# A change to a kernel

A Trainium2 kernel in Tile for eight cores. Each change is traced through the code before it is run; then its result is given, and at the end why.

## The inputs

From the reference program:

~~~python
kernel_name = 'mk_decoder_postln_d1_seqx_r8_868f24'
~~~

The reference program's inputs, by name, type and shape, before any split over the cores:

~~~text
x: bfloat16 [128, 64, 128]
ctx_1024: bfloat16 [128, 64, 128]
L0_attn_q_proj: bfloat16 [128, 128]
L0_attn_k_proj: bfloat16 [128, 128]
L0_attn_v_proj: bfloat16 [128, 128]
L0_attn_o_proj: bfloat16 [128, 128]
L0_xattn_W_Q: bfloat16 [16, 128, 8]
L0_xattn_W_K: bfloat16 [16, 128, 8]
L0_xattn_W_V: bfloat16 [16, 128, 8]
L0_xattn_g_w: bfloat16 [128, 128]
L0_xattn_g_b: bfloat16 [128]
L0_xattn_out_w: bfloat16 [128, 128]
L0_xattn_out_b: bfloat16 [128]
L0_ffn_expert_sel: bfloat16 [32, 128]
L0_ffn_keys: bfloat16 [32, 128, 64]
L0_ffn_values: bfloat16 [32, 64, 128]
~~~

## The kernel

This version passes the check below. Parts that the changes do not touch are left out, as marked.

~~~python
import numpy as np
import ml_dtypes
from concourse import mybir
F32 = mybir.dt.float32
BF = mybir.dt.bfloat16
I32 = mybir.dt.int32
A = mybir.AluOpType
AF = mybir.ActivationFunctionType
X = mybir.AxisListType.X
S, T = 64, 1024
G1 = 512
N1 = T // G1
T1 = G1 // 128
GT = 256
NG = T // GT
TG = GT // 128
BIG = 1e30
# ... lines 18 to 24 stand in the diff
def _consts():
    p = np.arange(128)
    head = p // 8
    blk = np.zeros((128, 32))
    blk[p, head] = 1.0
    msk4 = (head[:, None] % 4 == np.arange(4)[None, :]).astype(np.float64)
    dsel = np.zeros((128, 4, 32))
    for j in range(4):
        dsel[:, j, 8 * j : 8 * j + 8] = 1.0
    r = p % 64
    s = np.tile(np.arange(64), 2)
    lt = np.where(s[None, :] > r[:, None], -BIG, 0.0)
    ln = np.where(r[:, None] > s[None, :], -BIG, 0.0)
    caus = (np.arange(64)[None, :] >= r[:, None]).astype(np.float64)
    groups = (
        dict(ident=np.eye(128), blk=blk, msk4=msk4, lt=lt, dsel=dsel.reshape(128, 128)),
        dict(cmat=np.eye(128) - 1.0 / 128, bones8=(head[:, None] == head[None, :]) / 8.0,
             ones128=np.full((128, 128), 1.0 / 128), ln=ln, caus=caus),
    )
    off, packed = {}, []
    for i, names in enumerate(groups):
# ... lines 46 to 49 left out
        packed.append(np.concatenate(list(names.values()), 1).astype(ml_dtypes.bfloat16))
    e = p % 8
    base = (np.arange(0, 8, 2, dtype=np.float32) + 0.4 * 8) / (1.4 * 8)
    power = np.arange(-32, 32, dtype=np.float32) / 512.0
    scale = base[None, :] ** power[:, None]
# ... lines 55 to 59 left out
    for sgn in (1, -1):
        sc = scale[:, e // 2].T if sgn == 1 else 1.0 / scale[:, e // 2].T
        dec = gam[head][:, None].astype(np.float64) ** (sgn * n[None, :])
        tabs.append(np.cos(ang)[:, e // 2].T * sc * dec)
        tabs.append(np.sin(ang)[:, e // 2].T * sc * dec)
    return packed, off, np.concatenate(tabs, 1).astype(np.float32)
def kernel(tc, ins, outs):
    nc = tc.nc
    mm = nc.tensor.matmul
    packed, off, cf_np = _consts()
    cb_d = [nc.inline_tensor(v, name=f"constb{i}") for i, v in enumerate(packed)]
    cf_d = nc.inline_tensor(cf_np, name="constf")
    out = outs[0]
    with tc.sbuf_pool(name="per", bufs=1) as per, tc.sbuf_pool(name="sb", bufs=2) as sb:
        def tile(shape, dt, name):
            return per.tile(shape, dt, name=name)
        nc.scalar.preload_act_table_set("natural_log_exp_and_others")
        x_tok = [tile([128, T1, 128], BF, f"x_tok{g}") for g in range(N1)]
        c_tok = [tile([128, T1, 128], BF, f"c_tok{g}") for g in range(N1)]
        cb = [tile([128, v.shape[1]], BF, f"cb{i}") for i, v in enumerate(packed)]
        cf = tile([128, 4, 64], F32, "cf")
        wts = {k: tile([128, 128], BF, f"w_{k}") for k in ("q", "k", "v", "o", "g", "ow")}
        names = dict(q="L0_attn_q_proj", k="L0_attn_k_proj", v="L0_attn_v_proj", o="L0_attn_o_proj",
                     g="L0_xattn_g_w", ow="L0_xattn_out_w")
        w2 = {k: tile([128, 16, 8], BF, f"w2{k}") for k in "KVQ"}
        gb = tile([128, 1], BF, "gb")
        ob = tile([128, 1], BF, "ob")
        sel = tile([32, 128], BF, "sel")
        keys = tile([128, 32, 64], BF, "keys")
        vals = tile([128, 16, 128], BF, "vals")
        def tok(d, g):
            return d[:, :, :].flatten().rearrange("(g p t d) -> g p t d", g=N1, p=128, t=T1)[g]
# ... lines 92 to 95 left out
        ld(out=wts["q"][:], in_=ins[names["q"]][:, :])
        la(out=wts["k"][:], in_=ins[names["k"]][:, :])
        for g in range(1, N1):
            ld(out=x_tok[g][:], in_=tok(ins["x"], g))
        la(out=wts["v"][:], in_=ins[names["v"]][:, :])
        for g in range(N1):
            ld(out=c_tok[g][:], in_=tok(ins["ctx_1024"], g))
        for k in "KVQ":
            ld(out=w2[k][:], in_=ins[f"L0_xattn_W_{k}"][:, :, :].rearrange("h d e -> d h e"))
        ld(out=cf[:], in_=cf_d[:, :].rearrange("p (a b) -> p a b", a=4))
        ld(out=cb[1][:], in_=cb_d[1][:, :])
        for k in ("o", "g", "ow"):
            ld(out=wts[k][:], in_=ins[names[k]][:, :])
        ld(out=gb[:], in_=ins["L0_xattn_g_b"][:].unsqueeze(1))
        ld(out=ob[:], in_=ins["L0_xattn_out_b"][:].unsqueeze(1))
        ld(out=sel[:], in_=ins["L0_ffn_expert_sel"][:, :])
        ld(out=keys[:], in_=ins["L0_ffn_keys"][:, :, :].rearrange("e d f -> d e f"))
        ld(out=vals[:], in_=ins["L0_ffn_values"][:, :, :].rearrange("e (a c) v -> (e a) c v", a=4))
        def C(k):
            i, o, n = off[k]
            return cb[i][:, o : o + n]
        ident = C("ident")
        dsel = C("dsel").rearrange("p (j c) -> p j c", j=4)
        caus = C("caus")
        eps = tile([128, 1], F32, "eps")
        nc.vector.memset(eps[:], 1e-5)
        ones_row = tile([1, GT], BF, "ones_row")
        nc.vector.memset(ones_row[:], 1.0)
        ones_blk = tile([128, 128], BF, "ones_blk")
        nc.vector.memset(ones_blk[:], 1.0)
        vexp1 = tile([128, 32, 160], BF, "vexp1")
        vexp2 = tile([128, 32, 160], BF, "vexp2")
        nc.vector.memset(vexp1[:], 0.0)
        nc.gpsimd.memset(vexp2[:], 0.0)
        mskf = tile([128, 4], F32, "mskf")
        nc.vector.tensor_copy(mskf[:], C("msk4"))
        def bf_groups(name):
            return [tile([128, G1], BF, f"{name}{g}") for g in range(N1)]
# ... lines 134 to 143 stand in the diff
                              reason="all four row groups start together")
        def blocks(vexp, tg, j):
            return vexp[:, tg, 32 * j : 32 * j + 32]
        def put_vexp(copy, vexp, g, p):
            o = vexp[:, g * T1 * 4 : (g + 1) * T1 * 4].rearrange("p a (j c) -> p a j c", c=40)[:, :, :, 0:8]
            copy(o, p[:].rearrange("p (a j d) -> p a j d", j=4, d=8))
        def rot(o, p, tab):
# ... lines 151 to 159 stand in the diff
                for t in range(T1):
                    mm(p[:, t:G1:T1], tok_tile[:, t], ident, start=t == 0, stop=True, skip_group_check=True)
            def token_major(p, src, w):
                for t in range(T1):
                    mm(p[:, t * 128 : (t + 1) * 128], src[:, t * 128 : (t + 1) * 128], w, start=t == 0, stop=True, skip_group_check=True)
# ... lines 165 to 177 stand in the diff
                    nc.vector.tensor_tensor(sq[:], src[g][:], src[g][:], A.mult)
# ... lines 179 to 184 stand in the diff
                nc.vector.tensor_tensor(prod[:], nqk[:, 0], nqk[:, 1], A.mult)
                bmax = sb.tile([128, 1], F32, name="bmax")
# ... lines 187 to 208 stand in the diff
                            half = slice(64 * h, 64 * h + 64)
                            mm(psc[:, h], C("lt")[half], ident[half, half].unsqueeze(1).broadcast_to([64, 8, 64]),
                               start=True, stop=False, tile_position=(64 * h, 0), skip_group_check=True)
                        for tl in range(2):
                            for b in range(2):
                                for h in range(2):
                                    gg = 2 * g2 + h
                                    rows = slice(32 * gg, 32 * gg + 32)
                                    c0 = (pair * 2 + tl) * 128 + b * 64
# ... lines 218 to 224 stand in the diff
                            for den in range(2):
                                for b in range(2):
# ... lines 227 to 489 stand in the diff
        for t in range(8):
            g, tl = t // T1, t % T1
            psc = pp.tile([128, 4, 512], F32, name="pscx", tag="a")
            for gg in range(4):
                mm(psc[:, gg, 0:256], C("ln")[0:64], C("ident")[0:64, 0:64].unsqueeze(1).broadcast_to([64, 4, 64]),
                   start=True, stop=False, tile_position=(0, 0), skip_group_check=True)
            for b in range(2):
                for gg in range(4):
                    for j in range(4):
                        rows = slice(32 * gg, 32 * gg + 32)
                        c0 = tl * 128 + b * 64
                        mm(psc[64 * b : 64 * b + 64, gg, j * 64 : (j + 1) * 64], qexp[g][rows, j, c0 : c0 + 64], kT[g][rows, c0 : c0 + 64],
                           start=False, stop=True, tile_position=(32 * gg, 64 * b), skip_group_check=True)
            sc = psc[:, :, 0:256].rearrange("p g (j s) -> p g j s", s=64)
            m = sb.tile([128, 4, 4], F32, name="mx")
            nc.vector.tensor_reduce(m[:], sc, X, A.max)
            P = sb.tile([128, 4, 4, 64], F32, name="Px")
            nc.vector.tensor_tensor(P[:], sc, m[:].unsqueeze(3).broadcast_to([128, 4, 4, 64]), A.subtract)
            nc.scalar.activation(P[:], P[:], AF.Exp, scale=SCALE)
            den = sb.tile([128, 4, 4], F32, name="denx")
            nc.vector.tensor_reduce(den[:], P[:], X, A.add)
            nc.vector.reciprocal(den[:], den[:])
            Pb = sb.tile([128, 4, 4, 64], BF, name="Pbx")
            nc.vector.tensor_tensor(Pb[:], P[:], den[:].unsqueeze(3).broadcast_to([128, 4, 4, 64]), A.mult)
            PT = sb.tile([128, 16, 64], BF, name="PTx")
            ppt = pp.tile([128, 2, 2, 512], F32, name="pptx", tag="b")
            for b in range(2):
                rows = slice(64 * b, 64 * b + 64)
                for h in range(16):
                    mm(ppt[rows, b, h // 8, (h % 8) * 64 : (h % 8 + 1) * 64], Pb[rows, h // 4, h % 4], C("ident")[rows, rows],
                       start=True, stop=True, tile_position=(64 * b, 64 * b), skip_group_check=True)
                nc.vector.tensor_copy(PT[rows].rearrange("p (a h) n -> p a (h n)", a=2), ppt[rows, b])
            pav = pp.tile([128, 2, 512], F32, name="pavx", tag="a")
            for j in range(4):
                for b in range(2):
                    for gg in range(4):
                        rows = slice(64 * b, 64 * b + 64)
                        mm(pav[32 * gg : 32 * gg + 32, b, 0:64], blocks(vexp1, t * 4 + gg, j)[rows], PT[rows, gg * 4 + j],
                           start=j == 0, stop=j == 3, tile_position=(64 * b, 32 * gg), skip_group_check=True)
            nc.vector.tensor_copy(attnT[g][:, tl * 128 : (tl + 1) * 128].rearrange("p (b n) -> p b n", n=64), pav[:, :, 0:64])
~~~

## The check

Each version is built for the chip and then run in the instruction-level simulator with its race detector on. The run must end, and the outputs must be finite and agree with the reference within bounds. A version can fail by a data race, a semaphore race, a deadlock, NaN or inf, wrong values, a read of memory that it has not written, or a refusal by the build. The simulator fills memory that was never written with NaN and refuses most reads of bytes that still belong to an earlier tile. Tile gives a tile its slot at its first write; tiles of one tag take their slots in the order in which the code first writes them, while other ready work may be reordered; a deadlock over slots is found when the kernel is built.

## Change 1, to the kernel above

~~~diff
--- before.py
+++ after.py
@@ -18,7 +18,7 @@
 SCALE = float(1.0 / np.sqrt(8.0))
 SAFE = 40.0
 FFN_KINDS = (("PD", "PD", "PP", "PD"), ("PD", "SP", "PD", "SP"))
-STAGGER = 5.0
+GROUP_AT = (13.0, 15.0, 20.0, 22.0)
 def input_shard_spec():
     ax = ("core_a", "core_b", "hbm")
     return {"x": (ax, None, None), "ctx_1024": (ax, None, None)}
@@ -134,10 +134,14 @@
         xT, cT, qT, kT, k2, attnT = (bf_groups(n) for n in ("xT", "cT", "qT", "kT", "k2", "attnT"))
         qexp = [tile([128, 4, G1], BF, f"qexp{g}") for g in range(N1)]
         k2exp = [tile([128, 4, G1], BF, f"k2exp{g}") for g in range(N1)]
-        wT = {k: tile([128, 128], BF, f"wT_{k}") for k in ("q", "k", "v", "o", "g", "ow", "q2r", "k2r", "v2c")}
+        wT = {k: tile([128, 128], BF, f"wT_{k}") for k in ("o", "g", "ow", "q2r", "k2r", "v2c")}
+        wqkv = tile([128, 3, 128], BF, "wqkv")
+        wT.update({k: wqkv[:, i] for i, k in enumerate("qkv")})
         obr = tile([1, 128], BF, "obr")
         selT = tile([128, 32], BF, "selT")
         bad = tile([1, 1], I32, "bad")
+        okf = tile([128, 1], F32, "okf")
+        okf_all = tile([128, 8, 1], F32, "okf_all")
         sc_ok = [tile([128, 1], F32, f"sc_ok{g}") for g in range(N1)]
         def behind(inst, last):
             tc.add_manual_dep(inst.ins, last.ins.name, mybir.DependencyInfo(mybir.DependencyClass.Sync, mybir.DependencyReason.DATA),
@@ -151,9 +155,194 @@
             w = o.shape[-1]
             nc.vector.tensor_tensor(o.rearrange("p (b n) -> p b n", n=64), p.rearrange("p (b n) -> p b n", n=64),
                                     tab.unsqueeze(1).broadcast_to([128, w // 64, 64]), A.mult)
-        with tc.psum_pool(name="ps1", bufs=1) as pp:
-            def bank(tag="b", bufs=2):
-                return pp.tile([128, 512], F32, name=tag, tag=tag, bufs=bufs)
+        every = [tile([128, 8, GT], BF, f"every{g}") for g in range(NG)]
+        yo = [tile([128, TG, 128], BF, f"yo{g}") for g in range(NG)]
+        def rsqrt(sb, name, p):
+            l = sb.tile([128, GT], F32, name="lnv", bufs=4)
+            nc.scalar.activation(l[:], p, AF.Ln, bias=eps[:])
+            r = sb.tile([128, GT], F32, name=name, bufs=4)
+            nc.scalar.activation(r[:], l[:], AF.Exp, scale=-0.5)
+            return r
+        def norm(sb, pz, y):
+            sq = sb.tile([128, GT], BF, name="sq", bufs=4)
+            nc.scalar.activation(sq[:], pz[:, :GT], AF.Square)
+            yield 0.5
+            mm(pz[:, GT : 2 * GT], C("ones128"), sq[:], start=True, stop=True, skip_group_check=True)
+            r = rsqrt(sb, "rstd", pz[:, GT : 2 * GT])
+            yield 1.2
+            nc.vector.tensor_tensor(y[:], pz[:, :GT], r[:], A.mult)
+            yield 0.5
+        def group(g, sb, bank, wide, cc, sem):
+            g1, base = g // (G1 // GT), g % (G1 // GT) * GT
+            cols = slice(base, base + GT)
+            pz = bank()
+            mm(pz[:, :GT], wT["o"][:], attnT[g1][:, cols], start=True, stop=False, skip_group_check=True)
+            mm(pz[:, :GT], C("cmat"), xT[g1][:, cols], start=False, stop=True, skip_group_check=True)
+            yield 0.5
+            y1 = sb.tile([128, GT], BF, name="y1", bufs=4)
+            yield from norm(sb, pz, y1)
+            p = bank()
+            mm(p[:, :GT], w2["Q"][:].rearrange("p h e -> p (h e)"), y1[:], start=True, stop=True, skip_group_check=True)
+            mm(p[:, GT:], wT["q2r"][:], y1[:], start=False, stop=True, skip_group_check=True)
+            qcs = sb.tile([128, 2, GT], BF, name="qcs", bufs=4)
+            nc.vector.tensor_tensor(qcs[:].rearrange("p i (b n) -> p i b n", n=64), p[:].rearrange("p (i b n) -> p i b n", i=2, n=64),
+                                    cf[:, 0:2].unsqueeze(2).broadcast_to([128, 2, GT // 64, 64]), A.mult)
+            q = sb.tile([128, GT], BF, name="q", bufs=4)
+            nc.vector.tensor_tensor(q[:], qcs[:, 0], qcs[:, 1], A.add)
+            yield 1.2
+            pg = bank()
+            mm(pg[:, :GT], wT["g"][:], y1[:], start=True, stop=True)
+            hg = sb.tile([128, GT], BF, name="hg", bufs=4)
+            nc.vector.tensor_scalar(hg[:], pg[:, :GT], gb[:], None, A.add)
+            hc = sb.tile([128, GT], F32, name="hc", bufs=4)
+            nc.vector.tensor_scalar_max(hc[:], hg[:], -44.0)
+            u = sb.tile([128, GT], F32, name="u", bufs=4)
+            nc.scalar.activation(u[:], hc[:], AF.Exp, scale=-1.0)
+            nc.scalar.activation(u[:], u[:], AF.Ln, bias=1.0)
+            sg = sb.tile([128, GT], BF, name="sg", bufs=4)
+            nc.scalar.activation(sg[:], u[:], AF.Exp, scale=-1.0)
+            wgt = sb.tile([128, GT], BF, name="wgt", bufs=4)
+            nc.vector.tensor_tensor(wgt[:], hg[:], sg[:], A.mult)
+            sim = sb.tile([128, 4, 512], BF, name="sim")
+            for g2 in range(2):
+                psc = wide()
+                for tl in range(2):
+                    for j in range(4):
+                        for b in range(2):
+                            for h in range(2):
+                                gg = 2 * g2 + h
+                                rows = slice(32 * gg, 32 * gg + 32)
+                                c0 = tl * 128 + b * 64
+                                mm(psc[64 * b : 64 * b + 64, h, (tl * 4 + j) * 64 : (tl * 4 + j + 1) * 64],
+                                   k2exp[g1][rows, j, base + c0 : base + c0 + 64], q[rows, c0 : c0 + 64],
+                                   start=True, stop=True, tile_position=(32 * gg, 64 * b), skip_group_check=True)
+                last = nc.vector.tensor_tensor(sim[:, 2 * g2 : 2 * g2 + 2].rearrange("p h (a n) -> p (h a) n", n=64),
+                                               psc[:].rearrange("p h (a n) -> p (h a) n", n=64),
+                                               caus.unsqueeze(1).broadcast_to([128, 16, 64]), A.mult)
+                yield 1.8
+            pret = wide()
+            for t in range(TG):
+                for j in range(4):
+                    for b in range(2):
+                        for gg in range(4):
+                            rows = slice(64 * b, 64 * b + 64)
+                            o = mm(pret[32 * gg : 32 * gg + 32, b, t * 64 : (t + 1) * 64],
+                                   blocks(vexp2, (g * TG + t) * 4 + gg, j)[rows], sim[rows, gg, (t * 4 + j) * 64 : (t * 4 + j + 1) * 64],
+                                   start=j == 0, stop=j == 3, tile_position=(64 * b, 32 * gg), skip_group_check=True)
+                            if gg < 2:
+                                behind(o, last)
+            ret = pret[:, :, 0 : GT // 2].rearrange("p b (t n) -> p t b n", n=64)
+            def tbn(a):
+                return a[:].rearrange("p (t b n) -> p t b n", b=2, n=64)
+            sq = sb.tile([128, GT], BF, name="sq", bufs=4)
+            nc.scalar.activation(tbn(sq), ret, AF.Square)
+            yield 1.0
+            mm(pret[:, 0, GT:], C("bones8"), sq[:], start=True, stop=True, skip_group_check=True)
+            r = rsqrt(sb, "rgn", pret[:, 0, GT:])
+            yield 1.2
+            rn = sb.tile([128, GT], BF, name="rn", bufs=4)
+            nc.vector.tensor_tensor(tbn(rn), ret, tbn(r), A.mult)
+            wr = sb.tile([128, GT], BF, name="wr", bufs=4)
+            nc.vector.tensor_tensor(wr[:], rn[:], wgt[:], A.mult)
+            yield 0.8
+            pz = bank()
+            mm(pz[:, :GT], wT["ow"][:], wr[:], start=True, stop=False, skip_group_check=True)
+            mm(pz[:, :GT], C("cmat"), y1[:], start=False, stop=False, skip_group_check=True)
+            mm(pz[:, :GT], obr[:], ones_row[:, :GT], start=False, stop=True, skip_group_check=True)
+            yield 0.5
+            y2 = sb.tile([128, GT], BF, name="y2", bufs=4)
+            yield from norm(sb, pz, y2)
+            pl = bank()
+            for t in range(TG):
+                mm(pl[:, t * 32 : (t + 1) * 32], y2[:, t * 128 : (t + 1) * 128], selT[:], start=t == 0, stop=True, skip_group_check=True)
+            lg = sb.tile([128, TG, 32], F32, name="lg", bufs=4)
+            nc.vector.tensor_scalar_max(lg[:].rearrange("p t e -> p (t e)"), pl[:, : TG * 32], -44.0)
+            gt_ = sb.tile([128, TG, 32], F32, name="gt", bufs=4)
+            nc.scalar.activation(gt_[:], lg[:], AF.Exp, scale=-1.0)
+            nc.scalar.activation(gt_[:], gt_[:], AF.Ln, bias=1.0)
+            nc.scalar.activation(gt_[:], gt_[:], AF.Exp, scale=-1.0)
+            yield 1.2
+            m8 = sb.tile([128, TG, 8], F32, name="m8", bufs=4)
+            gr = sb.tile([128, TG, 32], F32, name="gr", bufs=4)
+            for t in range(TG):
+                nc.vector.max(m8[:, t], gt_[:, t])
+            nc.vector.memset(m8[:, :, 4:8], -1.0)
+            for t in range(TG):
+                nc.vector.match_replace(gr[:, t], m8[:, t], gt_[:, t], 0.0)
+            gate = sb.tile([128, TG, 32, 4], BF, name="gate", bufs=4)
+            nc.vector.tensor_tensor(gate[:], gt_[:].unsqueeze(3).broadcast_to([128, TG, 32, 4]),
+                                    gr[:].unsqueeze(3).broadcast_to([128, TG, 32, 4]), A.subtract)
+            yield 1.2
+            pgb = bank()
+            for d in range(2):
+                for t in range(TG):
+                    mm(pgb[:, d * GT + t * 128 : d * GT + (t + 1) * 128], gate[:, t].rearrange("p e r -> p (e r)"), ident,
+                       start=d + t == 0, stop=True, skip_group_check=True)
+            gbc = sb.tile([128, 512], BF, name="gbc", bufs=4)
+            nc.scalar.copy(gbc[:], pgb[:])
+            yield 0.8
+            po = bank()
+            for t in range(TG):
+                mm(po[:, t * 128 : (t + 1) * 128], y2[:, t:GT:TG], ident, start=t == 0, stop=False, skip_group_check=True)
+            kf = keys[:].rearrange("p e f -> p (e f)").rearrange("p (m c) -> p m c", c=16)
+            for c4 in range(4):
+                kind = FFN_KINDS[g == NG - 1][c4]
+                ph = wide()
+                for i in range(4):
+                    mm(ph[:, i // 2, i % 2 * GT : (i % 2 + 1) * GT], kf[:, :, 4 * c4 + i], y2[:], start=i % 2 == 0, stop=True, skip_group_check=True)
+                hh = sb.tile([128, 2, 512], BF, name="hh", bufs=4)
+                hr = sb.tile([128, 2, 512], BF, name="hr", bufs=4)
+                relu = [i for i in range(2) if kind[i] != "S"]
+                if relu:
+                    part = slice(relu[0], relu[-1] + 1)
+                    nc.scalar.activation(hr[:, part], ph[:, part], AF.Relu)
+                for i in range(2):
+                    if kind[i] == "S":
+                        nc.vector.scalar_tensor_tensor(hh[:, i], ph[:, i], 0.0, gbc[:], A.max, A.mult)
+                    else:
+                        (nc.vector if kind[i] == "D" else nc.gpsimd).tensor_tensor(hh[:, i], hr[:, i], gbc[:], A.mult)
+                for i in sorted(range(4), key=lambda i: kind[i // 2] == "P"):
+                    for t in range(TG):
+                        mm(po[:, t * 128 : (t + 1) * 128], hh[:, i // 2, i % 2 * GT + t : (i % 2 + 1) * GT : TG], vals[:, 4 * c4 + i],
+                           start=False, stop=False, skip_group_check=True)
+                yield 1.6
+            st = sb.tile([128, TG, 6], F32, name="bnst", bufs=4)
+            mv = sb.tile([128, TG, 2], F32, name="mv", bufs=4)
+            rs = sb.tile([128, TG], F32, name="rs3", bufs=4)
+            for t in range(TG):
+                nc.vector.bn_stats(st[:, t], po[:, t * 128 : (t + 1) * 128])
+            for t in range(TG):
+                nc.vector.bn_aggr(mv[:, t], st[:, t])
+            nc.scalar.activation(rs[:], mv[:, :, 1], AF.Ln, bias=eps[:])
+            nc.scalar.activation(rs[:], rs[:], AF.Exp, scale=-0.5)
+            for t in range(TG):
+                nc.vector.tensor_scalar(yo[g][:, t], po[:, t * 128 : (t + 1) * 128], mv[:, t, 0:1], rs[:, t : t + 1], A.subtract, A.mult)
+            inc = cc.remote_dma_broadcast_einops(every[g][:], yo[g][:].rearrange("p t d -> p (t d)"), remote_sem=sem, repeat="R p f -> S p R f")
+            cc.wait_inc(sem, inc, acquire=[every[g][:]])
+            nc.sync.dma_start(out=out[:, :, :].flatten().rearrange("(r g p f) -> g p r f", r=8, g=NG, p=128)[g], in_=every[g][:])
+        def interleave(streams):
+            live = [(at, i, steps) for i, (at, steps) in enumerate(streams)]
+            while live:
+                live.sort(key=lambda e: e[:2])
+                at, i, steps = live.pop(0)
+                dur = next(steps, None)
+                if dur is not None:
+                    live.append((at + dur, i, steps))
+        def chain(*steps):
+            for s in steps:
+                yield from s
+        def first_weights():
+            pw = bank()
+            for i, k in enumerate("qkv"):
+                mm(pw[:, i * 128 : (i + 1) * 128], wts[k][:], ident, start=i == 0, stop=True, skip_group_check=True)
+            nc.vector.tensor_copy(wqkv[:], pw[:, 0:384].rearrange("p (i c) -> p i c", i=3))
+            yield 0.5
+        groups8 = [list(range(8))]
+        flat = [e[:] for e in every]
+        with tc.psum_pool(name="ps", bufs=1) as pp, \
+             tc.collective(replica_groups=groups8, shared_outs=flat + [okf_all[:]], sems=NG + 1) as cc:
+            def bank():
+                return pp.tile([128, 512], F32, name="m", tag="m", bufs=4)
             def wide():
                 return pp.tile([128, 2, 512], F32, name="w", tag="w", bufs=2)
             def transposed(p, tok_tile):
@@ -165,13 +354,14 @@
             def qk(g):
                 p = bank()
                 transposed(p, x_tok[g])
-                nc.vector.tensor_copy(xT[g][:], p[:])
+                nc.scalar.copy(xT[g][:], p[:])
+                yield 0.5
                 pqk = wide()
-                pq, pk = pqk[:, 0], pqk[:, 1]
-                mm(pq, wT["q"][:], xT[g][:], start=True, stop=True)
-                mm(pk, wT["k"][:], xT[g][:], start=True, stop=True)
-                nc.scalar.copy(qT[g][:], pq)
-                nc.scalar.copy(kT[g][:], pk)
+                for i, k in enumerate("qk"):
+                    mm(pqk[:, i], wT[k], xT[g][:], start=True, stop=True)
+                nc.scalar.copy(qT[g][:], pqk[:, 0])
+                nc.vector.tensor_copy(kT[g][:], pqk[:, 1])
+                yield 1.0
                 pn = bank()
                 for i, src in enumerate((qT, kT)):
                     sq = sb.tile([128, G1], BF, name="sqb", bufs=4)
@@ -179,6 +369,12 @@
                     for t in range(T1):
                         mm(pn[32 * t : 32 * t + 32, i * 128 : (i + 1) * 128], C("blk"), sq[:, t * 128 : (t + 1) * 128],
                            start=True, stop=True, tile_position=(0, 32 * t), skip_group_check=True)
+                for j in range(4):
+                    if j < 2:
+                        nc.scalar.activation(qexp[g][:, j], pqk[:, 0], AF.Copy, scale=mskf[:, j : j + 1])
+                    else:
+                        nc.vector.tensor_scalar_mul(qexp[g][:, j], qT[g][:], mskf[:, j : j + 1])
+                yield 0.5
                 nqk = sb.tile([128, 2, 2], F32, name="nqk")
                 nc.vector.tensor_reduce(nqk[:], pn[:, 0:256].rearrange("p (i b n) -> p i b n", b=2, n=64), X, A.max)
                 prod = sb.tile([128, 2], F32, name="prod")
@@ -187,22 +383,20 @@
                 nc.vector.tensor_reduce(bmax[:], prod[:], X, A.max)
                 bok = sb.tile([128, 1], BF, name="bok")
                 nc.vector.tensor_single_scalar(bok[:], bmax[:], (SAFE / SCALE) ** 2, A.is_le)
+                yield 0.5
                 pf = bank()
                 mm(pf[:, 0:1], ones_blk[:], bok[:], start=True, stop=True)
                 nc.vector.tensor_scalar(sc_ok[g][:], pf[:, 0:1], 127.5, SCALE, A.is_ge, A.mult)
-                for j in range(4):
-                    if j < 2:
-                        nc.scalar.activation(qexp[g][:, j], pq, AF.Copy, scale=mskf[:, j : j + 1])
-                    else:
-                        nc.vector.tensor_scalar_mul(qexp[g][:, j], qT[g][:], mskf[:, j : j + 1])
+                yield 0.5
             def values(g):
                 p = bank()
-                token_major(p, xT[g], wT["v"][:])
-                put_vexp(nc.vector.tensor_copy if g else nc.scalar.copy, vexp1, g, p)
+                token_major(p, xT[g], wT["v"])
+                put_vexp(nc.scalar.copy, vexp1, g, p)
+                yield 0.5
             def softmax_attention(g):
-                pav = pp.tile([128, 2, 512], F32, name="avd", tag="avd", bufs=1)
+                pav = [bank(), bank()]
                 for pair in range(T1 // 2):
-                    P = sb.tile([128, 4, 512], BF, name="P", bufs=3)
+                    P = sb.tile([128, 4, 512], BF, name="P", bufs=2)
                     for g2 in range(2):
                         psc = wide()
                         for h in range(2):
@@ -218,7 +412,7 @@
                                     mm(psc[64 * b : 64 * b + 64, h, tl * 256 : (tl + 1) * 256], kT[g][rows, c0 : c0 + 64], qexp[g][rows, :, c0 : c0 + 64],
                                        start=False, stop=True, tile_position=(32 * gg, 64 * b), skip_group_check=True)
                         last = nc.scalar.activation(P[:, 2 * g2 : 2 * g2 + 2], psc[:], AF.Exp, scale=sc_ok[g][:])
-                        yield
+                        yield 1.1
                     for tl in range(2):
                         t = pair * 2 + tl
                         for j in range(4):
@@ -227,263 +421,94 @@
                                     for gg in range(4):
                                         rows = slice(64 * b, 64 * b + 64)
                                         lhs = dsel[rows, j] if den else blocks(vexp1, (g * T1 + t) * 4 + gg, j)[rows]
-                                        o = mm(pav[32 * gg : 32 * gg + 32, b, den * 256 + t * 64 : den * 256 + (t + 1) * 64],
+                                        o = mm(pav[b][32 * gg : 32 * gg + 32, den * 256 + t * 64 : den * 256 + (t + 1) * 64],
                                                lhs, P[rows, gg, (tl * 4 + j) * 64 : (tl * 4 + j + 1) * 64],
                                                start=j == 0 and not den, stop=j == 3, tile_position=(64 * b, 32 * gg), skip_group_check=True)
                                         if gg < 2:
                                             behind(o, last)
+                yield 1.0
                 w = T1 * 64
                 l = sb.tile([128, 2, w], F32, name="lden")
-                nc.scalar.activation(l[:], pav[:, :, 256 : 256 + w], AF.Ln)
+                for b in range(2):
+                    nc.scalar.activation(l[:, b], pav[b][:, 256 : 256 + w], AF.Ln)
                 r = sb.tile([128, 2, w], F32, name="rden")
                 nc.scalar.activation(r[:], l[:], AF.Exp, scale=-1.0)
-                nc.vector.tensor_tensor(attnT[g][:].rearrange("p (t b n) -> p t b n", b=2, n=64),
-                                        pav[:, :, 0:w].rearrange("p b (t n) -> p t b n", n=64),
-                                        r[:].rearrange("p b (t n) -> p t b n", n=64), A.mult)
-            def rest():
+                at = attnT[g][:].rearrange("p (t b n) -> p t b n", b=2, n=64)
+                for b in range(2):
+                    nc.vector.tensor_tensor(at[:, :, b], pav[b][:, 0:w].rearrange("p (t n) -> p t n", n=64),
+                                            r[:, b].rearrange("p (t n) -> p t n", n=64), A.mult)
+                yield 1.0
+            def weights():
                 for k, n in (("q2r", "Q"), ("k2r", "K")):
                     o = wT[k][:].rearrange("p (a two) -> p a two", two=2)
                     i = w2[n][:].rearrange("p h (a two) -> p (h a) two", two=2)
-                    nc.vector.tensor_scalar_mul(o[:, :, 0], i[:, :, 1], -1.0)
-                    nc.vector.tensor_copy(o[:, :, 1], i[:, :, 0])
+                    nc.gpsimd.tensor_scalar_mul(o[:, :, 0], i[:, :, 1], -1.0)
+                    nc.gpsimd.tensor_copy(o[:, :, 1], i[:, :, 0])
                 vs = sb.tile([128, 16], F32, name="vs")
                 nc.vector.tensor_reduce(vs[:], w2["V"][:], X, A.add)
                 nc.vector.tensor_scalar_mul(vs[:], vs[:], 0.125)
                 nc.vector.tensor_tensor(wT["v2c"][:].rearrange("p (h e) -> p h e", e=8), w2["V"][:],
                                         vs[:].unsqueeze(2).broadcast_to([128, 16, 8]), A.subtract)
-                yield
-                for g in range(N1):
-                    p = bank()
-                    transposed(p, c_tok[g])
-                    nc.vector.tensor_copy(cT[g][:], p[:])
-                    yield
-                    pa, pr = bank(), bank()
-                    mm(pa[:], w2["K"][:].rearrange("p h e -> p (h e)"), cT[g][:], start=True, stop=True)
-                    mm(pr[:], wT["k2r"][:], cT[g][:], start=True, stop=True)
-                    ka = sb.tile([128, G1], BF, name="ka")
-                    kr = sb.tile([128, G1], BF, name="kr")
-                    rot(ka[:], pa[:], cf[:, 2])
-                    rot(kr[:], pr[:], cf[:, 3])
-                    nc.gpsimd.tensor_tensor(k2[g][:], ka[:], kr[:], A.add)
-                    yield
-                    p = bank()
-                    token_major(p, cT[g], wT["v2c"][:])
-                    put_vexp(nc.vector.tensor_copy, vexp2, g, p)
-                    for j in range(4):
-                        nc.vector.tensor_scalar_mul(k2exp[g][:, j], k2[g][:], mskf[:, j : j + 1])
-                    yield
+                yield 1.0
                 pw = bank()
-                mm(pw[:, 0:128], wts["o"][:], C("cmat"), start=True, stop=True, skip_group_check=True)
-                mm(pw[:, 128:256], wts["ow"][:], C("cmat"), start=False, stop=True, skip_group_check=True)
-                mm(pw[:, 256:384], wts["g"][:], ident, start=False, stop=True, skip_group_check=True)
+                for i, (k, m) in enumerate((("o", C("cmat")), ("ow", C("cmat")), ("g", ident))):
+                    mm(pw[:, i * 128 : (i + 1) * 128], wts[k][:], m, start=i == 0, stop=True, skip_group_check=True)
                 mm(pw[:, 384:416], sel[:], ident[0:32, 0:32], start=False, stop=True, skip_group_check=True)
                 for i, k in enumerate(("o", "ow", "g")):
                     nc.vector.tensor_copy(wT[k][:], pw[:, i * 128 : (i + 1) * 128])
                 nc.vector.tensor_copy(selT[:], pw[:, 384:416])
+                yield 1.0
                 pw = bank()
                 mm(pw[:1, 0:128], ob[:], C("cmat"), start=True, stop=True)
                 nc.vector.tensor_copy(obr[:], pw[:1, 0:128])
-                yield
-            pw = bank()
-            for i, k in enumerate("qkv"):
-                mm(pw[:, i * 128 : (i + 1) * 128], wts[k][:], ident, start=i == 0, stop=True, skip_group_check=True)
-            for i, k in enumerate("qkv"):
-                (nc.scalar.copy if i else nc.vector.tensor_copy)(wT[k][:], pw[:, i * 128 : (i + 1) * 128])
-            for g in range(N1):
-                qk(g)
-                values(g)
-            okm = sb.tile([1, 1], F32, name="okm")
-            nc.vector.tensor_tensor(okm[:], sc_ok[0][0:1], sc_ok[1][0:1], A.min)
-            nc.vector.tensor_single_scalar(bad[:], okm[:], SCALE / 2, A.is_lt)
-            r = rest()
-            for g in range(N1):
-                for _ in softmax_attention(g):
-                    next(r, None)
-            for _ in r:
-                pass
+                yield 0.5
+            def retention_kv(g):
+                p = bank()
+                transposed(p, c_tok[g])
+                nc.vector.tensor_copy(cT[g][:], p[:])
+                yield 1.0
+                par = wide()
+                mm(par[:, 0], w2["K"][:].rearrange("p h e -> p (h e)"), cT[g][:], start=True, stop=True)
+                mm(par[:, 1], wT["k2r"][:], cT[g][:], start=True, stop=True)
+                ka = sb.tile([128, G1], BF, name="ka")
+                kr = sb.tile([128, G1], BF, name="kr")
+                rot(ka[:], par[:, 0], cf[:, 2])
+                rot(kr[:], par[:, 1], cf[:, 3])
+                nc.gpsimd.tensor_tensor(k2[g][:], ka[:], kr[:], A.add)
+                yield 1.5
+                p = bank()
+                token_major(p, cT[g], wT["v2c"][:])
+                put_vexp(nc.vector.tensor_copy, vexp2, g, p)
+                yield 1.0
+                for j in range(4):
+                    nc.vector.tensor_scalar_mul(k2exp[g][:, j], k2[g][:], mskf[:, j : j + 1])
+                yield 1.0
+            def share_flag():
+                nc.vector.tensor_tensor(okf[:], sc_ok[0][:], sc_ok[1][:], A.min)
+                inc = cc.remote_dma_broadcast_einops(okf_all[:], okf[:], remote_sem=cc.sems[NG], repeat="R p f -> S p R f")
+                cc.wait_inc(cc.sems[NG], inc, acquire=[okf_all[:]])
+                yield 5.0
+                okm = sb.tile([1, 1], F32, name="okm")
+                nc.vector.tensor_reduce(okm[:], okf_all[0:1, :, 0], X, A.min)
+                nc.vector.tensor_single_scalar(bad[:], okm[:], SCALE / 2, A.is_lt)
+                yield 0.5
+            streams = [(0.0, chain(first_weights(), qk(0), values(0), softmax_attention(0))),
+                       (5.0, chain(qk(1), values(1))),
+                       (8.8, softmax_attention(1)),
+                       (12.0, share_flag()),
+                       (6.0, chain(weights(), retention_kv(0), retention_kv(1)))]
+            streams += [(GROUP_AT[g], group(g, sb, bank, wide, cc, cc.sems[g])) for g in range(NG)]
+            interleave(streams)
         bad_r = nc.values_load(bad[0:1, 0:1], min_val=0, max_val=1, skip_runtime_bounds_check_because="is_lt yields 0 or 1")
         with tc.If(bad_r > 0):
             attention_exact(tc, nc, qexp, kT, blocks, vexp1, attnT, C)
-        every = [tile([128, 8, GT], BF, f"every{g}") for g in range(NG)]
-        yo = [tile([128, TG, 128], BF, f"yo{g}") for g in range(NG)]
-        with tc.psum_pool(name="ps2", bufs=1) as pp, \
-             tc.collective(replica_groups=[list(range(8))], shared_outs=[e[:] for e in every], sems=NG) as cc:
-            def bank(tag, bufs=1):
-                return pp.tile([128, 512], F32, name=tag, tag=tag, bufs=bufs)
-            def wide():
-                return pp.tile([128, 2, 512], F32, name="w2", tag="w2", bufs=2)
-            def rsqrt(name, p):
-                l = sb.tile([128, GT], F32, name="lnv")
-                nc.scalar.activation(l[:], p, AF.Ln, bias=eps[:])
-                r = sb.tile([128, GT], F32, name=name)
-                nc.scalar.activation(r[:], l[:], AF.Exp, scale=-0.5)
-                return r
-            def norm(pz, y):
-                sq = sb.tile([128, GT], BF, name="sq", bufs=3)
-                nc.scalar.activation(sq[:], pz[:, :GT], AF.Square)
-                yield 0.5
-                mm(pz[:, GT : 2 * GT], C("ones128"), sq[:], start=True, stop=True, skip_group_check=True)
-                r = rsqrt("rstd", pz[:, GT : 2 * GT])
-                yield 1.2
-                nc.vector.tensor_tensor(y[:], pz[:, :GT], r[:], A.mult)
-                yield 0.5
-            def group(g):
-                g1, base = g // (G1 // GT), g % (G1 // GT) * GT
-                cols = slice(base, base + GT)
-                pz = bank("m", 3)
-                mm(pz[:, :GT], wT["o"][:], attnT[g1][:, cols], start=True, stop=False, skip_group_check=True)
-                mm(pz[:, :GT], C("cmat"), xT[g1][:, cols], start=False, stop=True, skip_group_check=True)
-                yield 0.5
-                y1 = sb.tile([128, GT], BF, name="y1")
-                yield from norm(pz, y1)
-                p = bank("m", 3)
-                mm(p[:, :GT], w2["Q"][:].rearrange("p h e -> p (h e)"), y1[:], start=True, stop=True, skip_group_check=True)
-                mm(p[:, GT:], wT["q2r"][:], y1[:], start=False, stop=True, skip_group_check=True)
-                qcs = sb.tile([128, 2, GT], BF, name="qcs")
-                nc.vector.tensor_tensor(qcs[:].rearrange("p i (b n) -> p i b n", n=64), p[:].rearrange("p (i b n) -> p i b n", i=2, n=64),
-                                        cf[:, 0:2].unsqueeze(2).broadcast_to([128, 2, GT // 64, 64]), A.mult)
-                q = sb.tile([128, GT], BF, name="q")
-                nc.vector.tensor_tensor(q[:], qcs[:, 0], qcs[:, 1], A.add)
-                yield 1.2
-                pg = bank("m", 3)
-                mm(pg[:, :GT], wT["g"][:], y1[:], start=True, stop=True)
-                hg = sb.tile([128, GT], BF, name="hg")
-                nc.vector.tensor_scalar(hg[:], pg[:, :GT], gb[:], None, A.add)
-                hc = sb.tile([128, GT], F32, name="hc")
-                nc.vector.tensor_scalar_max(hc[:], hg[:], -44.0)
-                u = sb.tile([128, GT], F32, name="u")
-                nc.scalar.activation(u[:], hc[:], AF.Exp, scale=-1.0)
-                nc.scalar.activation(u[:], u[:], AF.Ln, bias=1.0)
-                sg = sb.tile([128, GT], BF, name="sg")
-                nc.scalar.activation(sg[:], u[:], AF.Exp, scale=-1.0)
-                wgt = sb.tile([128, GT], BF, name="wgt")
-                nc.vector.tensor_tensor(wgt[:], hg[:], sg[:], A.mult)
-                sim = sb.tile([128, 4, 512], BF, name="sim")
-                for g2 in range(2):
-                    psc = wide()
-                    for tl in range(2):
-                        for j in range(4):
-                            for b in range(2):
-                                for h in range(2):
-                                    gg = 2 * g2 + h
-                                    rows = slice(32 * gg, 32 * gg + 32)
-                                    c0 = tl * 128 + b * 64
-                                    mm(psc[64 * b : 64 * b + 64, h, (tl * 4 + j) * 64 : (tl * 4 + j + 1) * 64],
-                                       k2exp[g1][rows, j, base + c0 : base + c0 + 64], q[rows, c0 : c0 + 64],
-                                       start=True, stop=True, tile_position=(32 * gg, 64 * b), skip_group_check=True)
-                    last = nc.vector.tensor_tensor(sim[:, 2 * g2 : 2 * g2 + 2].rearrange("p h (a n) -> p (h a) n", n=64),
-                                                   psc[:].rearrange("p h (a n) -> p (h a) n", n=64),
-                                                   caus.unsqueeze(1).broadcast_to([128, 16, 64]), A.mult)
-                    yield 1.8
-                pret = wide()
-                for t in range(TG):
-                    for j in range(4):
-                        for b in range(2):
-                            for gg in range(4):
-                                rows = slice(64 * b, 64 * b + 64)
-                                o = mm(pret[32 * gg : 32 * gg + 32, b, t * 64 : (t + 1) * 64],
-                                       blocks(vexp2, (g * TG + t) * 4 + gg, j)[rows], sim[rows, gg, (t * 4 + j) * 64 : (t * 4 + j + 1) * 64],
-                                       start=j == 0, stop=j == 3, tile_position=(64 * b, 32 * gg), skip_group_check=True)
-                                if gg < 2:
-                                    behind(o, last)
-                ret = pret[:, :, 0 : GT // 2].rearrange("p b (t n) -> p t b n", n=64)
-                def tbn(a):
-                    return a[:].rearrange("p (t b n) -> p t b n", b=2, n=64)
-                sq = sb.tile([128, GT], BF, name="sq", bufs=3)
-                nc.scalar.activation(tbn(sq), ret, AF.Square)
-                yield 1.0
-                pv = bank("m", 3)
-                mm(pv[:, :GT], C("bones8"), sq[:], start=True, stop=True)
-                r = rsqrt("rgn", pv[:, :GT])
-                yield 1.2
-                rn = sb.tile([128, GT], BF, name="rn")
-                nc.vector.tensor_tensor(tbn(rn), ret, tbn(r), A.mult)
-                wr = sb.tile([128, GT], BF, name="wr")
-                nc.vector.tensor_tensor(wr[:], rn[:], wgt[:], A.mult)
-                yield 0.8
-                pz = bank("m", 3)
-                mm(pz[:, :GT], wT["ow"][:], wr[:], start=True, stop=False, skip_group_check=True)
-                mm(pz[:, :GT], C("cmat"), y1[:], start=False, stop=False, skip_group_check=True)
-                mm(pz[:, :GT], obr[:], ones_row[:, :GT], start=False, stop=True, skip_group_check=True)
-                yield 0.5
-                y2 = sb.tile([128, GT], BF, name="y2")
-                yield from norm(pz, y2)
-                pl = bank("m", 3)
-                for t in range(TG):
-                    mm(pl[:, t * 32 : (t + 1) * 32], y2[:, t * 128 : (t + 1) * 128], selT[:], start=t == 0, stop=True, skip_group_check=True)
-                lg = sb.tile([128, TG, 32], F32, name="lg")
-                nc.vector.tensor_scalar_max(lg[:].rearrange("p t e -> p (t e)"), pl[:, : TG * 32], -44.0)
-                gt_ = sb.tile([128, TG, 32], F32, name="gt")
-                nc.scalar.activation(gt_[:], lg[:], AF.Exp, scale=-1.0)
-                nc.scalar.activation(gt_[:], gt_[:], AF.Ln, bias=1.0)
-                nc.scalar.activation(gt_[:], gt_[:], AF.Exp, scale=-1.0)
-                yield 1.2
-                m8 = sb.tile([128, TG, 8], F32, name="m8")
-                gr = sb.tile([128, TG, 32], F32, name="gr")
-                for t in range(TG):
-                    nc.vector.max(m8[:, t], gt_[:, t])
-                nc.vector.memset(m8[:, :, 4:8], -1.0)
-                for t in range(TG):
-                    nc.vector.match_replace(gr[:, t], m8[:, t], gt_[:, t], 0.0)
-                gate = sb.tile([128, TG, 32, 4], BF, name="gate")
-                nc.vector.tensor_tensor(gate[:], gt_[:].unsqueeze(3).broadcast_to([128, TG, 32, 4]),
-                                        gr[:].unsqueeze(3).broadcast_to([128, TG, 32, 4]), A.subtract)
-                yield 1.2
-                pgb = bank("m", 3)
-                for d in range(2):
-                    for t in range(TG):
-                        mm(pgb[:, d * GT + t * 128 : d * GT + (t + 1) * 128], gate[:, t].rearrange("p e r -> p (e r)"), ident,
-                           start=d + t == 0, stop=True, skip_group_check=True)
-                gbc = sb.tile([128, 512], BF, name="gbc")
-                nc.scalar.copy(gbc[:], pgb[:])
-                yield 0.8
-                po = bank("po")
-                for t in range(TG):
-                    mm(po[:, t * 128 : (t + 1) * 128], y2[:, t:GT:TG], ident, start=t == 0, stop=False, skip_group_check=True)
-                kf = keys[:].rearrange("p e f -> p (e f)").rearrange("p (m c) -> p m c", c=16)
-                for c4 in range(4):
-                    kind = FFN_KINDS[g == NG - 1][c4]
-                    ph = wide()
-                    for i in range(4):
-                        mm(ph[:, i // 2, i % 2 * GT : (i % 2 + 1) * GT], kf[:, :, 4 * c4 + i], y2[:], start=i % 2 == 0, stop=True, skip_group_check=True)
-                    hh = sb.tile([128, 2, 512], BF, name="hh", bufs=4)
-                    hr = sb.tile([128, 2, 512], BF, name="hr", bufs=4)
-                    relu = [i for i in range(2) if kind[i] != "S"]
-                    if relu:
-                        part = slice(relu[0], relu[-1] + 1)
-                        nc.scalar.activation(hr[:, part], ph[:, part], AF.Relu)
-                    for i in range(2):
-                        if kind[i] == "S":
-                            nc.vector.scalar_tensor_tensor(hh[:, i], ph[:, i], 0.0, gbc[:], A.max, A.mult)
-                        else:
-                            (nc.vector if kind[i] == "D" else nc.gpsimd).tensor_tensor(hh[:, i], hr[:, i], gbc[:], A.mult)
-                    for i in sorted(range(4), key=lambda i: kind[i // 2] == "P"):
-                        for t in range(TG):
-                            mm(po[:, t * 128 : (t + 1) * 128], hh[:, i // 2, i % 2 * GT + t : (i % 2 + 1) * GT : TG], vals[:, 4 * c4 + i],
-                               start=False, stop=False, skip_group_check=True)
-                    yield 1.6
-                st = sb.tile([128, TG, 6], F32, name="bnst")
-                mv = sb.tile([128, TG, 2], F32, name="mv")
-                rs = sb.tile([128, TG], F32, name="rs3")
-                for t in range(TG):
-                    nc.vector.bn_stats(st[:, t], po[:, t * 128 : (t + 1) * 128])
-                for t in range(TG):
-                    nc.vector.bn_aggr(mv[:, t], st[:, t])
-                nc.scalar.activation(rs[:], mv[:, :, 1], AF.Ln, bias=eps[:])
-                nc.scalar.activation(rs[:], rs[:], AF.Exp, scale=-0.5)
-                for t in range(TG):
-                    nc.vector.tensor_scalar(yo[g][:, t], po[:, t * 128 : (t + 1) * 128], mv[:, t, 0:1], rs[:, t : t + 1], A.subtract, A.mult)
-                inc = cc.remote_dma_broadcast_einops(every[g][:], yo[g][:].rearrange("p t d -> p (t d)"),
-                                                     remote_sem=cc.sems[g], repeat="R p f -> S p R f")
-                cc.wait_inc(cc.sems[g], inc, acquire=[every[g][:]])
-                nc.sync.dma_start(out=out[:, :, :].flatten().rearrange("(r g p f) -> g p r f", r=8, g=NG, p=128)[g], in_=every[g][:])
-            live = [(STAGGER * g, g, group(g)) for g in range(NG)]
-            while live:
-                live.sort(key=lambda e: e[:2])
-                at, g, steps = live.pop(0)
-                dur = next(steps, None)
-                if dur is not None:
-                    live.append((at + dur, g, steps))
+            with tc.psum_pool(name="psr", bufs=1) as ppr, \
+                 tc.collective(replica_groups=groups8, shared_outs=flat, sems=NG) as ccr:
+                def bank_r():
+                    return ppr.tile([128, 512], F32, name="mr", tag="mr", bufs=4)
+                def wide_r():
+                    return ppr.tile([128, 2, 512], F32, name="wr2", tag="wr2", bufs=2)
+                interleave([(20.0 * g, group(g, sb, bank_r, wide_r, ccr, ccr.sems[g])) for g in range(NG)])
 def attention_exact(tc, nc, qexp, kT, blocks, vexp1, attnT, C):
     mm = nc.tensor.matmul
     with tc.psum_pool(name="ps1x", bufs=1) as pp, tc.sbuf_pool(name="sb1x", bufs=1) as sb:
~~~

### Trace

1. Hunks in order.
 - `STAGGER` becomes `GROUP_AT = (13.0, 15.0, 20.0, 22.0)`.
 - `wT` q/k/v become slices of `wqkv`; `okf` and `okf_all` are added.
 - `every`, `yo`, `rsqrt`, `norm` and `group` move up; many `sb` tags get `bufs=4`. The group variance goes into `pret[:, 0, GT:]`, and `po` takes tag m.
 - `interleave`, `chain` and `first_weights` are new. One PSUM pool `ps` replaces `ps1` and `ps2`: tag m with 4 slots, tag w with 2 slots of two banks. The collective gets `NG + 1` semaphores and opens before all matmuls.
 - `qk`, `values`, `softmax_attention`, `weights` and `retention_kv` become timed generators; `pav` becomes two m banks; `P` has 2 slots.
 - `share_flag` broadcasts the safety flag; streams are merged.
 - The fallback reruns all groups under `tc.If`, with pool `psr` and collective `ccr`.

2. PSUM capacity. m holds 4 × 1 bank and w holds 2 × 2 banks: 8 of 8. The pool closes before `ps1x` opens, and that one presumably closes at its `with` before `psr`, which has the same 8. Space closes.

3. Program order from `interleave`, which sorts by time then index. Stream 0: `first_weights` 0; qk(0) at 0.5, 1.0, 2.0, 2.5, 3.0; values 3.5; softmax(0) at 4.0, 5.1, 6.2, 7.3, 8.4, 9.4. qk(1): 5.0, 5.5, 6.5, 7.0, 7.5; values(1) 8.0. softmax(1): 8.8, 9.9, 11.0, 12.1, 13.2, 14.2. weights: 6.0, 7.0, 8.0; retention_kv(0): 8.5, 9.5, 11.0, 12.0; retention_kv(1): 13.0, 14.0, 15.5, 16.5. A group at s: pz s to s+2.2, p s+2.7, psc s+3.9 and s+5.7, pret s+7.5 to s+9.7, pz s+10.5 to s+12.7, pl s+13.2, pgb s+15.6, po s+16.4 to s+22.8.

4. Can tag m deadlock? `pav` is called early but takes slots at its first write: pav(0) is live 6.2 to 9.4, pav(1) 11.0 to 14.2, so never four together. At 6.5 to 7.0: pav(0) two, `pn` one, leaving one for transients; at 7.0 qk(1) (index 1) goes before weights (index 4). At 13.0: pav(1) two, retention `p`, group 0 `pz`: four; `p` is read in its own step. Late trips: po0 29.4–35.8, po1 31.4–37.8, pz of group 2 30.5–32.7, pz of group 3 32.5–34.7. Between 32.5 and 32.7 that is exactly four, and only group 0's `ph` (32.6, tag w) falls there. At 33.2 `pl` of group 2 joins three. Last: po2 36.4, pgb of group 3 at 37.6 with po1 and po2 is three. No first write in code order needs a fifth slot.

5. Can tag w deadlock? `pqk` of qk(1) spans 5.5 to 6.5, since the masked copies read `pqk[:, 0]` in the next step; softmax(0) at 6.2 takes the other slot. pret0 is 20.5–22.7 and pret1 22.5–24.7; in 22.5–22.7 no w tile is first written (group 2's first psc is 23.9). pret2 is 27.5–29.7 and pret3 29.5–31.7; in between nothing, as group 0's `ph` is at 29.4 and then 31.0. At 31.0 and 31.4 one slot is free for transient `ph`. Fits, by small margins that are fixed numbers.

6. SBUF rotations. `sim` has 2 slots: 16.9–20.5, 18.9–22.5, 23.9–27.5, 25.9–29.5, at most two live. `P` with 2: pair 0 is consumed at 6.2 before pair 1 is written, and softmax(1) begins after 8.4. Four slots cover four groups for `y1`, `wgt`, `y2`, `gbc`. `sqb` rotates over qk calls that do not overlap. The fallback at 20·g overlaps two groups only: group 0's tail at 22.8 holds `po` and transient `ph`.

7. SBUF total, as `bufs=4` grew much. Persistent about 88.8 KB (vexp 20,480, `every` 16,384, expanded queries/keys 16,384, six bf groups 12,288, others). `sb` about 101.6 KB, hh and hr 16,384 of it, `sim` and `P` 16,384. The fallback's `sb1x` adds about 8 KB. Near 200 KB against about 213,000 bytes usable; more than 5 KiB free even with small tiles.

8. `has_written` bits. Does the new `mm(pret[:, 0, GT:], C("bones8"), ..., start=True)` damage `ret`? The Trainium skill's PSUM page says `first_mm` clears bits over the bank and leaves data. All accumulation into `pret` has ended, since `sq` reads it first, and `rn` still reads the data. Columns 256–511 do not meet 0–127. The full-array matmul waits on `sq`, hence on the row-tiled ones; no row-tile overlap there. `po` keeps its single group: t=0 starts, the rest do not.

9. `pav[b]`: bank b takes only row tile `64 * b`. Order is t, j, den, b, gg; den=0, j=0 starts, den=1 lands on clear bits and overwrites; t=1's start clears bits of finished columns only. `behind(o, last)` still names this generator's own last activation. Values unchanged.

10. New names. `wqkv` is written at 0.0 before qk reads `wT["q"]`; callers of q/k/v dropped `[:]` or use the AP, and o, g, ow, q2r, k2r, v2c remain tiles. `wT["o"]` 7.0 and `obr` 8.0 precede group 0 at 13.0; `attnT[0]` 9.4, `k2exp[0]` 12.0 before 16.9; `attnT[1]` 14.2, `k2exp[1]` 16.5 and vexp2's second half 15.5 before group 2's 23.9. `sc_ok[1]` 7.5 precedes 8.8 and 12.0. `vexp1` second half 8.0 precedes 13.2 and 11.0. None is read unwritten.

11. Engines. GpSimd gets `tensor_scalar_mul` and `tensor_copy` on SBUF only. `nc.scalar.copy` reads PSUM and writes SBUF. The final multiply has one PSUM input (`pav[b]`) and SBUF `r`. `pqk[:, 0]` is read by ScalarE, `pqk[:, 1]` by VectorE: separate banks.

12. Flag exchange. `okf` [128, 1] is repeated over R into `okf_all` [128, 8, 1], the form used for `every` with f = 256. Semaphore index 4 is distinct from 0–3, and `sems=NG + 1` covers it. `acquire=[okf_all[:]]` precedes the reduce over `[0:1, :, 0]` to [1, 1]. Every core sends before it waits, and no send depends on a peer's flag. `bad` is now the same on all cores, so all enter or skip the fallback together, which its `ccr` needs.

13. Could a peer's rerun overwrite `every` while the first output DMA reads it? `ccr` lists `flat` in `shared_outs`, the same declaration that guards the first use; its internals are not printed. The Trainium skill does not say. The branch runs only if a score bound fails.

14. Forecast. The closest access is the w slot in 29.5–29.7, closed by group 0's `ph` falling at 29.4 and 31.0; the riskiest new write is the variance into `pret`, closed by `sq` and data-preserving `first_mm`. The residual doubt is the collective inside `tc.If`. Nothing traced fails, so a pass is expected.

Verdict before the run: it passes the check (chance of passing: 74 in 100).

### Result

The version passed the check.

## Why change 1 passed

A near version deadlocked:

~~~text
concourse.bass_interp.DeadlockException: Deadlock detected!
Tile y1_1238 (needed by I-1289, InstTensorTensor from kernel.py::173) is waiting for a slot of tag 'y1' (without tag= or offset=, a tile's tag is its name) of pool 'sb' (bufs=2); all of that tag's slots are held by y1_1008, y1_974.
If the tiles on a line above must be live at the same time, raise bufs= for their tag or give some of them another tag.
Core 0, ins I-1365, InstMatmult from kernel.py::185 deadlocked waiting for instruction I-1289, InstTensorTensor from kernel.py::173 to complete in instruction I-1365
[cut]
~~~

From that version to this one (the hunks that bear on the fault; 8 others are left out):

~~~diff
--- before.py
+++ after.py
@@ -180,27 +180,27 @@
             mm(pz[:, :GT], C("cmat"), xT[g1][:, cols], start=False, stop=True, skip_group_check=True)
             yield 0.5
-            y1 = sb.tile([128, GT], BF, name="y1")
+            y1 = sb.tile([128, GT], BF, name="y1", bufs=4)
             yield from norm(sb, pz, y1)
             p = bank()
             mm(p[:, :GT], w2["Q"][:].rearrange("p h e -> p (h e)"), y1[:], start=True, stop=True, skip_group_check=True)
             mm(p[:, GT:], wT["q2r"][:], y1[:], start=False, stop=True, skip_group_check=True)
-            qcs = sb.tile([128, 2, GT], BF, name="qcs")
+            qcs = sb.tile([128, 2, GT], BF, name="qcs", bufs=4)
             nc.vector.tensor_tensor(qcs[:].rearrange("p i (b n) -> p i b n", n=64), p[:].rearrange("p (i b n) -> p i b n", i=2, n=64),
                                     cf[:, 0:2].unsqueeze(2).broadcast_to([128, 2, GT // 64, 64]), A.mult)
-            q = sb.tile([128, GT], BF, name="q")
+            q = sb.tile([128, GT], BF, name="q", bufs=4)
             nc.vector.tensor_tensor(q[:], qcs[:, 0], qcs[:, 1], A.add)
             yield 1.2
             pg = bank()
             mm(pg[:, :GT], wT["g"][:], y1[:], start=True, stop=True)
-            hg = sb.tile([128, GT], BF, name="hg")
+            hg = sb.tile([128, GT], BF, name="hg", bufs=4)
             nc.vector.tensor_scalar(hg[:], pg[:, :GT], gb[:], None, A.add)
-            hc = sb.tile([128, GT], F32, name="hc")
+            hc = sb.tile([128, GT], F32, name="hc", bufs=4)
             nc.vector.tensor_scalar_max(hc[:], hg[:], -44.0)
-            u = sb.tile([128, GT], F32, name="u")
+            u = sb.tile([128, GT], F32, name="u", bufs=4)
             nc.scalar.activation(u[:], hc[:], AF.Exp, scale=-1.0)
             nc.scalar.activation(u[:], u[:], AF.Ln, bias=1.0)
-            sg = sb.tile([128, GT], BF, name="sg")
+            sg = sb.tile([128, GT], BF, name="sg", bufs=4)
             nc.scalar.activation(sg[:], u[:], AF.Exp, scale=-1.0)
-            wgt = sb.tile([128, GT], BF, name="wgt")
+            wgt = sb.tile([128, GT], BF, name="wgt", bufs=4)
             nc.vector.tensor_tensor(wgt[:], hg[:], sg[:], A.mult)
             sim = sb.tile([128, 4, 512], BF, name="sim")
~~~

Most easily broken: the four groups, which were already interleaved 5.0 apart, now start at `GROUP_AT`, so tags that had two slots can need more. By the yields, `y1` is first written at start + 2.2 and last read by `C("cmat"), y1[:]` at start + 10.5. With `GROUP_AT`, group 0 holds its tile from 15.2 to 23.5 and group 1 from 17.2 to 25.5; group 2 first writes at 22.2. Three tiles must be live.

The near version had bufs=2, and its message names exactly that: y1_1238 waits while y1_1008 and y1_974 hold both slots. I-1289 is the multiply that ends `norm`. I-1365 is the first matmul into `p`, reading that `y1`; with the start times printed here, group 2's falls at 22.7.

The rest of the cycle is likely, since the message does not print it: the holder's last reader is group 0's matmul into its second `pz`, at 23.5. That `pz` shares tag m with `p`, and the rule given for Tile is that tiles of one tag are first written in code order. So `pz` cannot pass `p`, `p` waits for `y1`, and `y1` waits for `pz`'s matmul.

`y1 = sb.tile([128, GT], BF, name="y1", bufs=4)` gives each group its own slot in the merged run. The near version was refused at the build, so it gave no program.

On a chip. No chip run of this version is shown, and a pass in the simulator leaves that open.

The trace in hindsight. Step 6 decided it: "Four slots cover four groups" closes the tag that blocked the near version, though the step did not work out that three `y1` tiles overlap, from 22.2 to 23.5. Steps 4 and 5 recount correctly: tag m reaches exactly four at 32.5 to 32.7, and tag w has both slots held at 22.5 to 22.7 and at 29.5 to 29.7 with no further first write. The pass settles that the slots of those tags suffice, the space in step 7 and the variance written into `pret` in step 8, for the simulator. Step 13 rested on unprinted internals of the collective; whether the checked inputs took the `tc.If` arm is not shown, so the rerun is not run as far as the page tells.

To carry over. When streams are interleaved by given start times, take each tag's first write and last read per stream, count the tiles live together, and compare with bufs; then check whether the last reader stands behind the waiting tile in another tag's first-write order.
